# A change to a kernel

A Trainium2 kernel in raw Bass. Each change is traced through the code before it is run; then its result is given, and at the end why.

## The inputs

From the reference program:

~~~python
kernel_name = 'mk_vit_tower_d2_tok_img256_r4_1a9884'
~~~

The reference program's inputs, by name, type and shape:

~~~text
x: float32 [128, 128, 64, 3]
L0_tok_ln0_g: float32 [192]
L0_tok_ln0_b: float32 [192]
L0_tok_ln1_g: float32 [128]
L0_tok_ln1_b: float32 [128]
L0_tok_conv1_w: float32 [128, 128, 5, 3]
L0_tok_conv1_b: float32 [128]
L0_tok_conv2_w: float32 [128, 128, 5, 2]
L0_tok_conv2_b: float32 [128]
L0_tok_conv3_w: float32 [256, 128, 5, 2]
L0_tok_conv3_b: float32 [256]
L0_tok_out_w: float32 [128, 64]
L0_tok_out_b: float32 [64]
L0_attn_conv_w: float32 [64, 64, 5]
L0_attn_conv_b: float32 [64]
L0_attn_sqrt_beta: float32 [1, 1, 64]
L0_attn_ln_w: float32 [64]
L0_attn_ln_b: float32 [64]
L0_attn_q_w: float32 [64, 64]
L0_attn_q_b: float32 [64]
L0_attn_k_w: float32 [64, 64]
L0_attn_k_b: float32 [64]
L0_attn_v_w: float32 [64, 64]
L0_attn_v_b: float32 [64]
L0_attn_out_w: float32 [64, 64]
L0_attn_out_b: float32 [64]
L0_attn_gammas: float32 [8, 1, 1]
L0_ffn_router_w: float32 [8, 64]
L0_ffn_w1: float32 [8, 64, 64]
L0_ffn_b1: float32 [8, 64]
L0_ffn_w2: float32 [8, 64, 64]
L0_ffn_b2: float32 [8, 64]
L1_attn_W_Q: float32 [256, 64]
L1_attn_W_K: float32 [64, 64]
L1_attn_W_V: float32 [64, 64]
L1_attn_wq: float32 [4, 64]
L1_attn_wk: float32 [64]
L1_attn_wv: float32 [64]
L1_attn_Wg0: float32 [64, 128]
L1_attn_bg0: float32 [64]
L1_attn_Wg1: float32 [64, 128]
L1_attn_bg1: float32 [64]
L1_attn_Wout: float32 [64, 128]
L1_attn_bout: float32 [64]
L1_ffn_route_id: int32 [64]
L1_ffn_Wi: float32 [128, 64]
L1_ffn_bi: float32 [128]
L1_ffn_Wr: float32 [2, 16, 128, 128]
L1_ffn_br: float32 [2, 16, 128]
L1_ffn_Ws: float32 [2, 1, 128, 128]
L1_ffn_bs: float32 [2, 1, 128]
L1_ffn_Wo: float32 [64, 128]
L1_ffn_bo: float32 [64]
~~~

## The kernel

This version passes the check below. Parts that the changes do not touch are left out, as marked.

~~~python
from contextlib import ExitStack
import concourse.bass as bass
import numpy as np
from concourse import mybir
F32 = mybir.dt.float32
BF16 = mybir.dt.bfloat16
I32 = mybir.dt.int32
ALU = mybir.AluOpType
ACT = mybir.ActivationFunctionType
AX_X = mybir.AxisListType.X
B, T, J, D = 128, 128, 64, 64
PAIRS = B // 2
# ... lines 13 to 17 left out
NH1, C1, WIN, ROT = 4, 64, 16, 16
QB = 32
NBLK = 2 * T // QB
# ... lines 21 to 23 left out
def after(eng, sem, count):
    if isinstance(count, int) and count <= 0:
        return
    eng.wait_ge(sem, count)
def after_all(eng, carrier, *waits):
    for sem, n in waits:
        after(eng, sem, n)
    if any(not isinstance(n, int) for _, n in waits):
        carrier()
def each_pair(eng, depth, body, unroll=2):
    peel = max(unroll, -(-depth // unroll) * unroll)
    for t in range(peel):
        body(t, t % unroll, lambda d, t=t: 0 <= t - d)
    with eng.Fori(peel, PAIRS - unroll + 1, unroll) as i:
        for k in range(unroll):
            body(i + k if k else i, k, lambda d: True)
    for t in range(PAIRS, PAIRS + depth):
        body(t, t % unroll, lambda d, t=t: t - d < PAIRS)
def last(count):
    return min(count, PAIRS) if isinstance(count, int) else count
def tower(nc, a, out):
    ctx = ExitStack()
    with ctx:
        def sb(name, shape, dt=F32, c=ctx):
            return c.enter_context(nc.sbuf_tensor(name, shape, dt))
# ... lines 49 to 56 left out
        psum = ctx.enter_context(nc.psum_tensor("psum", [128, 8, 512], F32))
        h_all = sb("h_all", [128, PAIRS, 2, D])
        ident = sb("ident", [128, 128])
# ... lines 60 to 95 left out
        self.nc, self.a, self.out, self.sb, self.sem = nc, a, out, sb, sem
        self.psum, self.h_all, self.ident = psum, h_all, ident
def token_stage(st, c):
    nc, a, psum, h_all, ident = st.nc, st.a, st.psum, st.h_all, st.ident
    def sb(n, s, dt=F32):
        return st.sb(n, s, dt, c)
# ... lines 102 to 106 left out
    bias = sb("conv_bias", [128, 4])
    ln0 = sb("ln0", [128, 2, 3, J])
    ln1 = sb("ln1", [128, 2, 2, J])
# ... lines 110 to 128 left out
    stats = sb("stats_t", [128, 8, 6])
    mv = sb("mv_t", [128, 8, 2])
    lnv = sb("lnv_t", [128, 8])
    rstd = sb("rstd_t", [128, 8])
    p1, p2, p3, pT, pO = (psum[:, k] for k in range(5))
# ... lines 134 to 143 left out
    res_turned, resT_ready, projected, h_written = sem("res_turned"), sem("resT_ready"), sem("projected"), sem("h_written")
# ... lines 145 to 148 left out
    with nc.Block() as block:
        @block.sync
        def _(sp):
            for dst, src in consts:
                sp.dma_start(dst, src).then_inc(loaded, 16)
            def body(t, par, live):
                if live(0) and not (isinstance(t, int) and t >= PAIRS):
                    after(sp, scaled, t - 1)
                    sp.dma_start(xin[:, par], a["x"][bass.ds(2 * t, 2)].rearrange("g t k -> t g k")).then_inc(x_loaded[par], 16)
# ... lines 158 to 165 left out
        def _(dve):
            def carry():
# ... lines 168 to 175 left out
            def body(t, par, live):
                q = 1 - par
                last = None
                if live(0) and not (isinstance(t, int) and t >= PAIRS):
                    after(dve, x_loaded[par], (t // 2 + 1) * 16 if isinstance(t, int) else (t + (2 - par)) * 8)
                    for g in range(2):
                        last = dve.bn_stats(stats[:, g], xin[:, par, g])
                if live(2):
                    after(dve, act1, t - 1)
                    for g in range(2):
                        last = dve.bn_stats(stats[:, 2 + g], y1[:, par, :, g])
                if live(4):
                    after(dve, act2, t - 3)
                    for g in range(2):
                        last = dve.bn_stats(stats[:, 4 + g], y2[:, par, :, g])
                if live(6):
                    after(dve, act3, t - 5)
                    for g in range(2):
                        last = dve.bn_stats(stats[:, 6 + g], y3[:, par, g])
                if last is not None:
# ... lines 196 to 198 left out
                    for k in slots:
                        for g in (2 * k, 2 * k + 1):
                            last = dve.bn_aggr(mv[:, g], stats[:, g])
                    last.then_inc(var_ready, 1)
                    dve.wait_ge(var_ready, t + 1)
                    last = None
                    for k, (src, dst, gam) in enumerate(((xin[:, par].rearrange("p g (j w) -> p w g j", w=3), s0, ln0),
                                                         (y1[:, par], s1, ln0), (y2[:, par], s2, ln1))):
                        if k in slots:
                            for g in range(2):
                                last = dve.scalar_tensor_tensor(out=dst[:, :, g], in0=src[:, :, g], scalar=mv[:, 2 * k + g, 0:1],
# ... lines 210 to 220 left out
                    for k, (src, dst, gam) in enumerate(((s0, cin1, ln0), (s1, cin2, ln0), (s2, cin3, ln1))):
                        if k in slots:
                            for g in range(2):
                                last = dve.scalar_tensor_tensor(out=dst[:, par, :, g, 2:2 + J], in0=src[:, :, g], scalar=rstd[:, 2 * k + g:2 * k + g + 1],
                                                                in1=gam[:, 1], op0=ALU.mult, op1=ALU.add)
                    if 3 in slots:
                        after(dve, res_turned, t - 7)
                        for g in range(2):
                            last = dve.tensor_scalar(resn[:, par, g], y3[:, par, g].rearrange("p h j -> p (h j)"), mv[:, 6 + g, 0:1], rstd[:, 6 + g:7 + g],
# ... lines 230 to 238 left out
        def _(act):
            act.preload_act_table_set("natural_log_exp_and_others")
            act.wait_ge(loaded, 16 * len(consts))
            def body(t, par, live):
                q = 1 - par
                if live(6) if isinstance(t, int) and t >= PAIRS else True:
                    act.wait_ge(var_ready, t + 1)
                    act.activation(lnv[:], mv[:, :, 1], ACT.Ln, bias=EPS).then_inc(ln_done, 1)
                    act.wait_ge(ln_done, t + 1)
                    act.activation(rstd[:], lnv[:], ACT.Exp, scale=-0.5).then_inc(rstd_ready, 1)
                if live(1):
                    after(act, conv1_done, t)
                    after(act, normed, t - 0)
                    act.activation(y1[:, q], c1, ACT.Relu, bias=bias[:, 0:1]).then_inc(act1, 1)
                if live(3):
                    after(act, conv2_done, t - 2)
                    act.activation(y2[:, q], c2, ACT.Relu, bias=bias[:, 1:2]).then_inc(act2, 1)
                if live(7):
                    after(act, res_turned, t - 6)
                    after(act, projected, t - 8)
                    act.activation(resT[:, q].rearrange("p (s g t) -> p g s t", s=2, g=2),
                                   pT[:, 0:256].rearrange("p (g s t) -> p g s t", g=2, s=2), ACT.Copy).then_inc(resT_ready, 1)
                if live(5):
                    after(act, conv3_done, t - 4)
                    act.activation(y3[:, q, :, 0], c3[:, 0], ACT.Relu, bias=bias[:, 2:3])
                    act.activation(y3[:, q, :, 1], c3[:, 1], ACT.Relu, bias=bias[:, 3:4]).then_inc(act3, 1)
            each_pair(act, 8, body)
        @block.tensor
        def _(pe):
# ... lines 268 to 273 left out
            def body(t, par, live):
# ... lines 275 to 310 left out
def distance_attention_stage(st, c):
    nc, a, psum, h_all, ident = st.nc, st.a, st.psum, st.h_all, st.ident
    def sb(n, s, dt=F32):
        return st.sb("at_" + n, s, dt, c)
# ... lines 315 to 328 left out
    hcur = sb("hcur", [128, 2, D])
    xh = sb("xh", [128, 2, 128])
    xT = sb("xT", [65, 2, 4 + T])
    hidn = sb("hidn", [128, 2, 128])
    hT = sb("hT", [65, 2, T])
    QT = sb("QT", [128, 2, 2 * T])
    KT = sb("KT", [128, 2, 4, 2 * T])
# ... lines 336 to 346 left out
    stats, mv, lnv, rstd = sb("stats", [128, 4, 6]), sb("mv", [128, 4, 2]), sb("lnv", [128, 4]), sb("rstd", [128, 4])
    S2 = [psum[:, 3 * p:3 * p + 3].rearrange("p b n -> p (b n)") for p in range(2)]
    X, Y = psum[:, 6], psum[:, 7]
# ... lines 350 to 364 left out
    with nc.Block() as block:
# ... lines 366 to 378 left out
        def _(dve):
            def carry():
# ... lines 381 to 408 left out
            def body(t, par, live):
                p0, p1 = par % 2, 1 - par % 2
# ... lines 411 to 425 left out
                    dve.tensor_copy(hcur[:], h_all[:, bass.ds(t, 1)].rearrange("p u s d -> p (u s) d")).then_inc(s["h_copied"], 1)
# ... lines 427 to 484 left out
                if live(4):
                    after(dve, s["out_done"], t - 3)
                    hv = h_all[:, bass.ds(t - 4, 1)].rearrange("p u s d -> p (u s) d")
                    dve.tensor_tensor(hv, X[:, 0:128].rearrange("p (s d) -> p s d", s=2), hv, ALU.add).then_inc(s["h_written"], 1)
# ... lines 489 to 497 left out
        def _(act):
# ... lines 499 to 514 left out
            def body(t, par, live):
                p0, p1 = par % 2, 1 - par % 2
# ... lines 517 to 538 left out
                if live(1):
                    after(act, s["x1_ready"], t)
                    act.activation(E[:, p1], E[:, p1], ACT.Exp).then_inc(s["e1_ready"], 1)
                if live(0):
                    after(act, s["var2"], t + 1)
                    act.activation(lnv[:, 2:4], mv[:, 2:4, 1], ACT.Ln, bias=1e-12).then_inc(s["ln2"], 1)
                    after(act, s["ln2"], t + 1)
                    act.activation(rstd[:, 2:4], lnv[:, 2:4], ACT.Exp, scale=-0.5).then_inc(s["rstd2"], 1)
                if live(3):
                    turned(t, 2)
                if live(4):
                    after(act, s["a_turned"], t - 3)
                    act.activation(aT[0:64].rearrange("p s n -> p (s n)"), X[0:64, 0:256], ACT.Copy).then_inc(s["aT_ready"], 1)
                if live(3):
                    turned(t, 3)
                if live(0):
                    after(act, s["hid_turned"], t + 1)
                    act.activation(hT[0:64].rearrange("p g (s t) -> p s g t", s=2),
                                   X[0:64, 0:256].rearrange("p (s g t) -> p s g t", s=2, g=2), ACT.Copy).then_inc(s["hT_ready"], 1)
                    after(act, s["q_done"], t + 1)
                    after(act, s["s_done"], t)
                    act.activation(QT[:].rearrange("p s n -> p (s n)"), Y, ACT.Copy).then_inc(s["q_ready"], 1)
# ... lines 561 to 564 left out
                    ins.then_inc(s["k_ready"], 1)
# ... lines 566 to 568 left out
                if live(2):
                    after(act, s["x2_ready"], t - 1)
                    after(act, s["pt_turned"], (t - 2) * 4)
                    act.activation(P[:], E[:, p0], ACT.Exp).then_inc(s["p_ready"], 1)
            each_pair(act, 4, body, 4)
        @block.tensor
        def _(pe):
# ... lines 576 to 580 left out
            def turn(t, r):
                if r == 0:
                    after(pe, s["p_ready"], t - 2)
                    after(pe, s["k_ready"], last(t))
                else:
                    after(pe, s["pt_ready"], (t - 3) * 4 + r)
                for n in range(4):
                    h = 4 * (r % 2) + n
                    base = HALF * h if r < 2 else SL + T * h
                    i = pe.transpose(Y[:, 128 * n:128 * n + 128], P[:, base:base + 128], ident[:])
                i.then_inc(s["pt_turned"], 1)
            def body(t, par, live):
                p0 = par % 2
                if live(0):
# ... lines 595 to 598 left out
                    i.then_inc(s["x_turned"], 1)
# ... lines 600 to 632 left out
                if live(4):
# ... lines 634 to 637 left out
                    i.then_inc(s["out_done"], 1)
# ... lines 639 to 647 left out
                if live(3):
# ... lines 649 to 656 left out
                    i.then_inc(s["pv_done"], 1)
                if live(0):
# ... lines 659 to 669 left out
                    i.then_inc(s["s_done"], 1)
            each_pair(pe, 4, body, 4)
def mixture_stage(st, c):
    nc, a, psum, h_all, ident = st.nc, st.a, st.psum, st.h_all, st.ident
    def sb(n, s, dt=F32):
        return st.sb("moe_" + n, s, dt, c)
# ... lines 676 to 680 left out
    hcur, hnew = sb("hcur", [128, 2, D]), sb("hnew", [128, 2, D])
    tok = sb("tok", [128, 2, 128])
    tokT, xT = sb("tokT", [128, 2, 2 * T]), sb("xT", [128, 2 * T])
# ... lines 684 to 688 left out
    stats, mv, lnv, rstd = sb("stats", [128, 2, 6]), sb("mv", [128, 2, 2]), sb("lnv", [128, 2]), sb("rstd", [128, 2])
# ... lines 690 to 696 left out
    with nc.Block() as block:
# ... lines 698 to 702 left out
        def _(dve):
            def carry():
                dve.tensor_copy(scrap[:], ident[:, 0:1])
            dve.wait_ge(loaded, 16 * len(consts))
            def body(t, par, live):
                q = 1 - par
                if live(0):
                    dve.tensor_copy(hcur[:], h_all[:, bass.ds(t, 1)].rearrange("p u s d -> p (u s) d")).then_inc(s["h_copied"], 1)
# ... lines 711 to 713 left out
                    i.then_inc(s["stats1"], 1)
# ... lines 715 to 717 left out
                    i.then_inc(s["var1"], 1)
# ... lines 719 to 725 left out
                if live(0):
# ... lines 727 to 738 left out
                    i.then_inc(s["max_done"], 1)
# ... lines 740 to 743 left out
                    dve.tensor_tensor(d12[:], m8[:, :, 1], m8[:, :, 0], ALU.subtract).then_inc(s["d_done"], 1)
# ... lines 745 to 751 left out
                    dve.tensor_scalar(den[:], e12[:], 1.0, None, ALU.add).then_inc(s["den_done"], 1)
# ... lines 753 to 755 left out
                    dve.tensor_tensor(w12[:, 1], w12[:, 0], e12[:], ALU.mult).then_inc(s["w2_done"], 1)
# ... lines 757 to 762 left out
                    dve.tensor_tensor(tok[:, :, 96:96 + NEXP], eq[:, 0], eq[:, 1], ALU.add).then_inc(s["lg_ready2"], 1)
                if live(1):
                    after(dve, s["down_done"], t)
                    hv = h_all[:, bass.ds(t - 1, 1)].rearrange("p u s d -> p (u s) d")
                    dve.tensor_tensor(hv, pY[:, 0:128].rearrange("p (s d) -> p s d", s=2), hv, ALU.add).then_inc(s["h_written"], 1)
            each_pair(dve, 1, body)
        @block.scalar
        def _(act):
            act.wait_ge(loaded, 16 * len(consts))
            def body(t, par, live):
                q = 1 - par
                if live(0):
                    act.preload_act_table_set("natural_log_exp_and_others")
                    after(act, s["var1"], t + 1)
                    act.activation(lnv[:], mv[:, :, 1], ACT.Ln, bias=EPS).then_inc(s["ln1"], 1)
                    after(act, s["ln1"], t + 1)
                    act.activation(rstd[:], lnv[:], ACT.Exp, scale=-0.5).then_inc(s["rstd1"], 1)
                    after(act, s["t_turned"], t + 1)
                    act.activation(xT[:], pX[:, 0:256], ACT.Copy).then_inc(s["xT_ready"], 1)
                    after(act, s["d_done"], t + 1)
                    act.activation(e12[:], d12[:], ACT.Exp).then_inc(s["e_done"], 1)
                    after(act, s["w_turned"], t + 1)
                    act.activation(tokT[:, par], pW[:, 0:256], ACT.Copy).then_inc(s["tokT_ready"], 1)
                    after(act, s["up_done"], t + 1)
                    after(act, s["down_done"], t)
                    for k in range(2):
                        i = act.activation(G[:, 2 * k:2 * k + 2].rearrange("p e n -> p (e n)"), pH[:, k], ACT.Gelu)
                    i.then_inc(s["gelu_done"], 1)
            each_pair(act, 1, body)
        @block.tensor
        def _(pe):
            pe.wait_ge(loaded, 16 * len(consts))
            def body(t, par, live):
                q = 1 - par
                if live(0):
                    after(pe, s["t_ready"], t + 1)
                    after(pe, s["lg_ready"], t)
                    for k in range(2):
                        i = pe.transpose(pX[:, 128 * k:128 * k + 128], tok[:, k], ident[:])
                    i.then_inc(s["t_turned"], 1)
                if live(1):
                    after(pe, s["g_ready"], t)
                    after(pe, s["h_written"], t - 1)
# ... lines 806 to 811 left out
                if live(0):
                    after(pe, s["xT_ready"], t + 1)
                    for k in range(2):
                        i = pe.matmul(pX[:, 8 * k:8 * k + 8], xT[:, 128 * k:128 * k + 128], router[:], start=True, stop=True)
# ... lines 816 to 818 left out
                    for k in range(2):
                        i = pe.transpose(pW[:, 128 * k:128 * k + 128], tok[:, k], ident[:])
# ... lines 821 to 825 left out
                    i.then_inc(s["up_done"], 1)
                    for e in range(NP):
                        i = pe.matmul(pC[:, e // 2, 256 * (e % 2):256 * (e % 2) + 256], sel[:, e], tokT[:, par], start=True, stop=True)
                    i.then_inc(s["cb_done"], 1)
            each_pair(pe, 1, body)
def window_attention_stage(st, c):
    nc, a, psum, h_all, ident = st.nc, st.a, st.psum, st.h_all, st.ident
    def sb(n, s, dt=F32):
        return st.sb("wa_" + n, s, dt, c)
    def sem(n):
        return st.sem("wa_" + n)
    NG = NH1 + 2
    W = NG * C1
    PIECES = [(0, 0, 16, 0, 32), (1, 0, 0, 16, 48), (2, 0, 0, 48, 16), (2, 1, 16, 0, 32), (3, 1, 0, 16, 48)]
    wqkv, wn = sb("wqkv", [D, W]), sb("wn", [128, W])
    cosq, sinq = sb("cosq", [128, 2 * NG, 8]), sb("sinq", [128, 2 * NG, 8])
    coso, sino = sb("coso", [128, NBLK, 8]), sb("sino", [128, NBLK, 8])
    mask, identb = sb("mask", [128, NBLK * KW], BF16), sb("identb", [128, 128], BF16)
    wg, wo4 = sb("wg", [C1, NH1, 65]), sb("wo4", [64, 2, D])
# ... lines 845 to 851 stand in the diff
    mx, P0 = sb("mx", [128, NBLK]), sb("P0", [128, NBLK, KW])
    PZ, PT = sb("PZ", [128, len(PIECES), 2, 192]), sb("PT", [128, len(PIECES) * 2, 128])
    rs, os = sb("rs", [128, NBLK]), sb("os", [128, NBLK * C1 + 64])
    OT = sb("OT", [65, 2, NH1, 128])
    stats, mv, lnv, rstd = sb("stats", [128, 2, 6]), sb("mv", [128, 2, 2]), sb("lnv", [128, 2]), sb("rstd", [128, 2])
# ... lines 857 to 863 stand in the diff
    loaded, zeroed, fold, fold_mm = sem("loaded"), sem("zeroed"), sem("fold"), sem("fold_mm")
    consts = [(wqkv[:], a["w_qkv"]), (wn[:], a["w_norm"].partition_broadcast(128)), (cosq[:], a["c_cosq"]), (sinq[:], a["c_sinq"]),
              (coso[:], a["c_coso"]), (sino[:], a["c_sino"]), (sq[:, 0], a["c_maskw"]),
              (wg[:], a["w_g"]), (wo4[:], a["w_o"]), (mrow[:], a["w_bout"])]
    with nc.Block() as block:
        @block.sync
        def _(sp):
            for dst, src in consts:
                sp.dma_start(dst, src).then_inc(loaded, 16)
        @block.gpsimd
        def _(pool):
            for k, (buf, v) in enumerate(((x[:], 0.0), (qkv[:, :, :, W:W + 1], 1.0), (KT[:], 0.0), (PZ[:], 0.0), (os[:], 0.0), (OT[64:65], 1.0))):
                pool.memset(buf, v).then_inc(zeroed, 1)
                pool.wait_ge(zeroed, k + 1)
        @block.vector
        def _(dve):
            def carry():
                dve.tensor_copy(scrap[:], ident[:, 0:1])
            dve.wait_ge(loaded, 16 * len(consts))
            dve.wait_ge(zeroed, 6)
            dve.tensor_copy(mask[:], sq[:, 0]).then_inc(fold, 1)
# ... lines 885 to 971 stand in the diff
            act.wait_ge(loaded, 16 * len(consts))
# ... lines 973 to 1020 stand in the diff
            pe.wait_ge(zeroed, 6)
            for h in range(NH1):
# ... lines 1023 to 1092 stand in the diff
        return st.sb("rf_" + n, s, dt, c)
    def sem(n):
        return st.sem("rf_" + n)
    wi, ws, wo = sb("wi", [D, HID]), sb("ws", [128, 2, HID + 1]), sb("wo", [HID, D])
    bi, bo, ones = sb("bi", [HID, 1]), sb("bo", [1, D]), sb("ones", [1, 128])
    eye = sb("eye", [128, 2, HID + 1])
    ri, rf, rv, rw, rx = sb("ri", [1, PAIRS], I32), sb("rf", [1, PAIRS]), sb("rv", [1, PAIRS]), sb("rw", [1, PAIRS]), sb("rx", [1, PAIRS], I32)
    wsel, weff = sb("wsel", [128, 2, 2, HID + 1]), sb("weff", [128, 2, 2, HID + 1])
    hcur, x, xT = sb("hcur", [128, 2, D]), sb("x", [128, 2, 128]), sb("xT", [D, 2 * T])
    H1, H2, H3 = sb("H1", [HID, 2, 2 * T]), sb("H2", [HID, 2 * T]), sb("H3", [HID, 2 * T])
    fin = sb("fin", [128, 2, 2, D])
    stats, mv, lnv, rstd = sb("stats", [128, 2, 6]), sb("mv", [128, 2, 2]), sb("lnv", [128, 2]), sb("rstd", [128, 2])
    scrap = sb("scrap", [128, 1])
    pX, pA, pB, pC, pO = (psum[:, k] for k in range(5))
    names = """h_copied stats1 var1 ln1 rstd1 x_ready x_turned xT_ready in_done H1_ready l1_done H2_ready l2_done H3_ready
               out_done fin_ready weff_ready""".split()
    s = {n: sem(n) for n in names}
    loaded, zeroed, fold = sem("loaded"), sem("zeroed"), sem("fold")
    w_loaded, stored = [sem("w_loaded0"), sem("w_loaded1")], [sem("stored0"), sem("stored1")]
    consts = [(wi[:], a["r_wi"]), (ws[:], a["r_ws"]), (wo[:], a["r_wo"]), (bi[:], a["r_bi"]), (bo[:], a["r_bo"]), (eye[:], a["c_eye"]), (ri[:], a["r_route"])]
    def count16(t, par):
        return (t // 2 + 1) * 16 if isinstance(t, int) else (t + (2 - par)) * 8
    with nc.Block() as block:
        @block.sync
        def _(sp):
# ... lines 1118 to 1120 left out
            def body(t, par, live):
                q = 1 - par
                if live(0):
                    after(sp, s["weff_ready"], t - 1)
                    n = sp.value_load(rx[0:1, bass.ds(t, 1)], min_val=0, max_val=NRT)
                    sp.dma_start(wsel[:, par].rearrange("p l n -> p (l n)"), a["r_wr"][bass.ds(n, 1)].rearrange("e p n -> (e p) n")).then_inc(w_loaded[par], 16)
            each_pair(sp, 0, body)
        @block.gpsimd
        def _(pool):
# ... lines 1130 to 1133 left out
            def body(t, par, live):
                after(pool, s["fin_ready"], t + 1)
                for g in range(2):
                    pool.dma_start(out[bass.ds(2 * t + g, 1)].rearrange("b (s t) d -> t (b s) d", s=2), fin[64 * g:64 * g + 64, par]).then_inc(stored[par], 16)
            each_pair(pool, 0, body)
# ... lines 1139 to 1141 left out
        def _(dve):
            def carry():
                dve.tensor_copy(scrap[:], ident[:, 0:1])
# ... lines 1145 to 1154 left out
            link(dve.tensor_tensor(rv[:], rv[:], rw[:], ALU.mult))
            link(dve.scalar_tensor_tensor(out=rf[:], in0=rf[:], scalar=float(-NRT), in1=rv[:], op0=ALU.add, op1=ALU.mult))
            link(dve.tensor_scalar(rx[:], rf[:], float(NRT), None, ALU.add))
            link(dve.tensor_tensor(ws[:], ws[:], eye[:], ALU.add))
            def body(t, par, live):
                q = 1 - par
                if live(0):
                    after(dve, w_loaded[par], count16(t, par))
                    after(dve, s["H3_ready"], t - 1)
                    dve.tensor_tensor(weff[:, par], wsel[:, par], ws[:], ALU.add).then_inc(s["weff_ready"], 1)
                    after(dve, s["x_ready"], t)
                    dve.tensor_copy(hcur[:], h_all[:, bass.ds(t, 1)].rearrange("p u s d -> p (u s) d")).then_inc(s["h_copied"], 1)
                    after(dve, s["h_copied"], t + 1)
                    for k in range(2):
                        i = dve.bn_stats(stats[:, k], hcur[:, k])
                    i.then_inc(s["stats1"], 1)
                    after_all(dve, carry, (s["stats1"], t + 1))
                    for k in range(2):
                        i = dve.bn_aggr(mv[:, k], stats[:, k])
                    i.then_inc(s["var1"], 1)
# ... lines 1175 to 1178 left out
                    i.then_inc(s["x_ready"], 1)
                if live(2):
# ... lines 1181 to 1183 left out
                    dve.tensor_tensor(fin[:, par], pO[:, 0:128].rearrange("p (s d) -> p s d", s=2),
                                      h_all[:, bass.ds(t - 2, 1)].rearrange("p u s d -> p (u s) d"), ALU.add).then_inc(s["fin_ready"], 1)
            each_pair(dve, 2, body)
        @block.scalar
        def _(act):
            act.preload_act_table_set("natural_log_exp_and_others")
            act.wait_ge(loaded, 16 * len(consts))
            def body(t, par, live):
                q = 1 - par
                if live(0):
                    after(act, s["var1"], t + 1)
                    act.activation(lnv[:], mv[:, :, 1], ACT.Ln, bias=EPS).then_inc(s["ln1"], 1)
                    after(act, s["ln1"], t + 1)
                    act.activation(rstd[:], lnv[:], ACT.Exp, scale=-0.5).then_inc(s["rstd1"], 1)
                if live(1):
                    after(act, s["l1_done"], t)
                    act.activation(H2[:], pB[:, 0:256], ACT.Relu, bias=weff[:, q, 0, HID:HID + 1]).then_inc(s["H2_ready"], 1)
                if live(0):
                    after(act, s["x_turned"], t + 1)
                    act.activation(xT[:], pX[0:64, 0:256], ACT.Copy).then_inc(s["xT_ready"], 1)
                if live(1):
                    after(act, s["l2_done"], t)
                    after(act, s["out_done"], t - 1)
                    act.activation(H3[:], pC[:, 0:256], ACT.Relu, bias=weff[:, q, 1, HID:HID + 1]).then_inc(s["H3_ready"], 1)
                if live(0):
                    after(act, s["in_done"], t + 1)
                    act.activation(H1[:, par], pA[:, 0:256], ACT.Relu, bias=bi[:]).then_inc(s["H1_ready"], 1)
            each_pair(act, 2, body)
        @block.tensor
        def _(pe):
            pe.wait_ge(loaded, 16 * len(consts))
            pe.wait_ge(zeroed, 2)
            def body(t, par, live):
                q = 1 - par
                if live(1):
                    after(pe, s["H1_ready"], t)
                    after(pe, s["weff_ready"], t)
                    pe.matmul(pB[:, 0:256], weff[:, q, 0, 0:HID], H1[:, q], start=True, stop=True).then_inc(s["l1_done"], 1)
                if live(0):
                    after(pe, s["x_ready"], t + 1)
                    for k in range(2):
                        i = pe.transpose(pX[:, 128 * k:128 * k + 128], x[:, k], ident[:])
                    i.then_inc(s["x_turned"], 1)
                if live(1):
                    after(pe, s["H2_ready"], t)
                    pe.matmul(pC[:, 0:256], weff[:, q, 1, 0:HID], H2[:], start=True, stop=True).then_inc(s["l2_done"], 1)
                if live(0):
                    after(pe, s["xT_ready"], t + 1)
                    pe.matmul(pA[:, 0:256], wi[:], xT[:], start=True, stop=True).then_inc(s["in_done"], 1)
                if live(1):
                    after(pe, s["H3_ready"], t)
                    after(pe, s["fin_ready"], t - 1)
                    for k in range(2):
                        pe.matmul(pO[:, 64 * k:64 * k + 64], H3[:, 128 * k:128 * k + 128], wo[:], start=True, stop=False)
                        i = pe.matmul(pO[:, 64 * k:64 * k + 64], ones[:], bo[:], start=False, stop=True)
                    i.then_inc(s["out_done"], 1)
            each_pair(pe, 2, body)
def _host_constants(i):
# ... lines 1242 to 1271 left out
    both = np.concatenate([np.tile(low, (2, H0)), np.tile(high, (2, H0))], axis=1)
# ... lines 1273 to 1306 left out
    to = (p % QB)[:, None] + (64 * (n // 4) + QB * (n % 2))[None]
# ... lines 1308 to 1354 left out
~~~

## The check

Each version is built for the chip and then run in the instruction-level simulator with its race detector on. The run must end, and the outputs must be finite and agree with the reference within bounds. A version can fail by a data race, a semaphore race, a deadlock, NaN or inf, wrong values, a read of memory that it has not written, or a refusal by the build. The simulator fills memory that was never written with NaN and refuses most reads of bytes that still belong to an earlier tile. The race detector takes semaphore waits and drains, with what follows from them, as order. Queue order serves between TensorE's matmuls and transposes, except in the row-tile case below; on another engine it does not order a compute instruction's write after an earlier compute instruction's read, whatever the distance. It also counts as data races, when nothing orders them, two engines on one PSUM bank and 32-partition quadrant, reads included; two matmuls from different row tiles of one tiling mode into one bank and quadrant; and two Pool instructions in which different Q7 cores both read or both write the same 16 partitions, the cores being counted from each operand's start partition. A wait on an engine's compute instruction covers its earlier compute instructions. Most reads of SBUF or PSUM bytes last written under another tensor's name are refused, padding included.

## Change 1, to the kernel above

~~~diff
--- before.py
+++ after.py
@@ -845,7 +845,7 @@
     mrow, mw = sb("mrow", [65, NH1, D]), sb("mw", [65, NH1, D])
     hcur, x, xT = sb("hcur", [128, 2, D]), sb("x", [128, 2, 128]), sb("xT", [D, 2 * T])
     sq, ms, lnms, rn = sb("sq", [128, 2, W]), sb("ms", [128, 2 * NG]), sb("lnms", [128, 2 * NG]), sb("rn", [128, 2 * NG])
-    qkv = sb("qkv", [128, 2, 2, W + 1])
+    qkv = sb("qkv", [128, 4, 2, W + 1])
     rt = [sb(f"rt{i}", [128, 2 * NG, 8]) for i in range(4)]
     ro = [sb(f"ro{i}", [128, NBLK, 8]) for i in range(4)]
     QT, KT = sb("QT", [C1, NBLK, NH1, QB]), sb("KT", [C1, 2, WIN + T])
@@ -857,7 +857,7 @@
     scrap = sb("scrap", [128, 1])
     p0, pQ, p3, pP, pO = psum[:, 0], psum[:, 1:3], psum[:, 3], psum[:, 4:6], psum[:, 6:8]
     osb = os[:, 0:NBLK * C1].rearrange("p (n c) -> p n c", n=NBLK)
-    names = """h_copied stats1 var1 ln1 rstd1 x_ready x_turned xT_ready qkv_done sq_done ms_done lnms_done rn_done n_done w_done
+    names = """h_copied stats1 var1 ln1 rstd1 x_ready x_turned xT_ready qkv_done raw_ready sq_done ms_done lnms_done rn_done n_done w_done
                r_done rope_ready q_turned k_turned q_ready k_ready s_done max_done p0_ready pz_ready p_turned p_ready pv_done
                rs_done os_done ro_done os_ready o_turned OT_ready out_done h_written""".split()
     s = {n: sem(n) for n in names}
@@ -885,87 +885,93 @@
             dve.tensor_copy(identb[:], ident[:]).then_inc(fold, 1)
             dve.wait_ge(fold_mm, 1)
             dve.tensor_tensor(mw[:], p0[0:65, 0:256].rearrange("p (h d) -> p h d", h=NH1), mrow[:], ALU.add).then_inc(fold, 1)
-            def rotate(v, cos, sin, tmp, sign, sem_mul, sem_out, n):
+            def products(v, cos, sin, tmp):
                 x1, x2 = v[:, :, C1 - ROT:C1:2], v[:, :, C1 - ROT + 1:C1:2]
-                for o, (u, w) in zip(tmp, ((x1, cos), (x2, sin), (x1, sin), (x2, cos))):
-                    i = dve.tensor_tensor(o[:], u, w[:], ALU.mult)
-                i.then_inc(sem_mul, 1)
-                after(dve, sem_mul, n)
-                dve.tensor_tensor(x1, tmp[0][:], tmp[1][:], ALU.subtract if sign > 0 else ALU.add)
-                i = dve.tensor_tensor(x2, tmp[3][:], tmp[2][:], ALU.add if sign > 0 else ALU.subtract)
-                i.then_inc(sem_out, 1)
-            def body(t, par, live):
-                q = 1 - par
-                if live(2):
-                    after(dve, s["pv_done"], t - 1)
+                for o, (u, m) in zip(tmp, ((x1, cos), (x2, sin), (x1, sin), (x2, cos))):
+                    i = dve.tensor_tensor(o, u, m, ALU.mult)
+                return i
+            def body(t, par, live):
+                def to(d):
+                    return last(t + 1 - d if d < 1 else t - (d - 1) if d > 1 else t)
+                v = qkv[:, (par - 1) % 4]
+                if live(0):
+                    after(dve, s["x_ready"], to(1))
+                    dve.tensor_copy(hcur[:], h_all[:, bass.ds(t, 1)].rearrange("p u s d -> p (u s) d")).then_inc(s["h_copied"], 1)
+                if live(5):
+                    after(dve, s["pv_done"], to(5))
                     for k in range(2):
                         i = dve.reciprocal(rs[:, 4 * k:4 * k + 4], pO[:, k, 0:260].rearrange("p (n e) -> p n e", e=65)[:, :, 64])
                     i.then_inc(s["rs_done"], 1)
-                    after(dve, s["rs_done"], t - 1)
-                    after(dve, s["o_turned"], t - 2)
+                if live(0):
+                    after(dve, s["h_copied"], to(0))
+                    for k in range(2):
+                        i = dve.bn_stats(stats[:, k], hcur[:, k])
+                    i.then_inc(s["stats1"], 1)
+                if live(5):
+                    after(dve, s["rs_done"], to(5))
+                    after(dve, s["o_turned"], to(6))
                     for k in range(2):
                         i = dve.tensor_tensor(osb[:, 4 * k:4 * k + 4], pO[:, k, 0:260].rearrange("p (n e) -> p n e", e=65)[:, :, 0:64],
                                               rs[:, 4 * k:4 * k + 4].unsqueeze(2).to_broadcast([128, 4, C1]), ALU.mult)
                     i.then_inc(s["os_done"], 1)
-                    after(dve, s["os_done"], t - 1)
-                    rotate(osb, coso, sino, ro, -1, s["ro_done"], s["os_ready"], t - 1)
-                if live(0):
-                    dve.tensor_copy(hcur[:], h_all[:, bass.ds(t, 1)].rearrange("p u s d -> p (u s) d")).then_inc(s["h_copied"], 1)
-                    after(dve, s["h_copied"], t + 1)
-                    for k in range(2):
-                        i = dve.bn_stats(stats[:, k], hcur[:, k])
-                    i.then_inc(s["stats1"], 1)
-                    after_all(dve, carry, (s["stats1"], t + 1))
+                if live(0):
+                    after_all(dve, carry, (s["stats1"], to(0)))
                     for k in range(2):
                         i = dve.bn_aggr(mv[:, k], stats[:, k])
                     i.then_inc(s["var1"], 1)
                 if live(1):
-                    after(dve, s["s_done"], t)
+                    after(dve, s["sq_done"], to(1))
+                    dve.tensor_reduce(ms[:], sq[:].rearrange("p k (g c) -> p (k g) c", c=C1), AX_X, ALU.add).then_inc(s["ms_done"], 1)
+                if live(5):
+                    after(dve, s["os_done"], to(5))
+                    products(osb, coso[:], sino[:], [o[:] for o in ro]).then_inc(s["ro_done"], 1)
+                if live(0):
+                    after(dve, s["rstd1"], to(0))
+                    after(dve, s["x_turned"], to(1))
+                    for k in range(2):
+                        i = dve.tensor_scalar(x[:, k, 0:D], hcur[:, k], mv[:, k, 0:1], rstd[:, k:k + 1], ALU.subtract, ALU.mult)
+                    i.then_inc(s["x_ready"], 1)
+                if live(5):
+                    after(dve, s["ro_done"], to(5))
+                    dve.tensor_tensor(osb[:, :, C1 - ROT:C1:2], ro[0][:], ro[1][:], ALU.add)
+                    dve.tensor_tensor(osb[:, :, C1 - ROT + 1:C1:2], ro[3][:], ro[2][:], ALU.subtract).then_inc(s["os_ready"], 1)
+                if live(3):
+                    after(dve, s["s_done"], to(3))
                     sc = p3[:, 0:NBLK * KW].rearrange("p (n k) -> p n k", n=NBLK)
                     dve.tensor_reduce(mx[:], sc, AX_X, ALU.max).then_inc(s["max_done"], 1)
-                    after(dve, s["max_done"], t)
-                    after(dve, s["pz_ready"], t - 1)
+                if live(1):
+                    after(dve, s["rn_done"], to(1))
+                    for k in range(2):
+                        vk = v[:, k, 0:W].rearrange("p (g c) -> p g c", g=NG)
+                        i = dve.tensor_tensor(vk, vk, rn[:, NG * k:NG * k + NG].unsqueeze(2).to_broadcast([128, NG, C1]), ALU.mult)
+                    i.then_inc(s["n_done"], 1)
+                if live(3):
+                    after(dve, s["max_done"], to(3))
+                    after(dve, s["pz_ready"], to(4))
                     dve.tensor_tensor(P0[:], sc, mx[:].unsqueeze(2).to_broadcast([128, NBLK, KW]), ALU.subtract).then_inc(s["p0_ready"], 1)
-                if live(0):
-                    after(dve, s["rstd1"], t + 1)
-                    after(dve, s["x_turned"], t)
-                    for k in range(2):
-                        i = dve.tensor_scalar(x[:, k, 0:D], hcur[:, k], mv[:, k, 0:1], rstd[:, k:k + 1], ALU.subtract, ALU.mult)
-                    i.then_inc(s["x_ready"], 1)
-                    after(dve, s["sq_done"], t + 1)
-                    dve.tensor_reduce(ms[:], sq[:].rearrange("p k (g c) -> p (k g) c", c=C1), AX_X, ALU.add).then_inc(s["ms_done"], 1)
-                if live(2):
-                    after(dve, s["out_done"], t - 1)
-                    hv = h_all[:, bass.ds(t - 2, 1)].rearrange("p u s d -> p (u s) d")
-                    dve.tensor_tensor(hv, p0[:, 0:128].rearrange("p (s d) -> p s d", s=2), hv, ALU.add).then_inc(s["h_written"], 1)
-                if live(0):
-                    after(dve, s["rn_done"], t + 1)
-                    after(dve, s["pv_done"], t - 1)
-                    v = qkv[:, par]
-                    for k in range(2):
-                        i = dve.tensor_tensor(v[:, k, 0:W].rearrange("p (g c) -> p g c", g=NG), pQ[:, k, 0:W].rearrange("p (g c) -> p g c", g=NG),
-                                              rn[:, NG * k:NG * k + NG].unsqueeze(2).to_broadcast([128, NG, C1]), ALU.mult)
-                    i.then_inc(s["n_done"], 1)
-                    after(dve, s["n_done"], t + 1)
+                if live(1):
+                    after(dve, s["n_done"], to(1))
                     for k in range(2):
                         i = dve.tensor_tensor(v[:, k, 0:W], v[:, k, 0:W], wn[:], ALU.mult)
                     i.then_inc(s["w_done"], 1)
-                    after(dve, s["w_done"], t + 1)
+                    after(dve, s["w_done"], to(1))
                     for k in range(2):
                         g = slice(NG * k, NG * k + NG)
-                        vk = v[:, k, 0:W].rearrange("p (g c) -> p g c", g=NG)
-                        x1, x2 = vk[:, :, C1 - ROT:C1:2], vk[:, :, C1 - ROT + 1:C1:2]
-                        for o, (u, w) in zip(rt, ((x1, cosq), (x2, sinq), (x1, sinq), (x2, cosq))):
-                            i = dve.tensor_tensor(o[:, g], u, w[:, g], ALU.mult)
+                        i = products(v[:, k, 0:W].rearrange("p (g c) -> p g c", g=NG), cosq[:, g], sinq[:, g], [o[:, g] for o in rt])
                     i.then_inc(s["r_done"], 1)
-                    after(dve, s["r_done"], t + 1)
+                if live(6):
+                    after(dve, s["out_done"], to(6))
+                    hv = h_all[:, bass.ds(t - 6, 1)].rearrange("p u s d -> p (u s) d")
+                    dve.tensor_tensor(hv, p0[:, 0:128].rearrange("p (s d) -> p s d", s=2), hv, ALU.add).then_inc(s["h_written"], 1)
+                if live(1):
+                    after(dve, s["r_done"], to(1))
                     for k in range(2):
                         g = slice(NG * k, NG * k + NG)
                         vk = v[:, k, 0:W].rearrange("p (g c) -> p g c", g=NG)
                         dve.tensor_tensor(vk[:, :, C1 - ROT:C1:2], rt[0][:, g], rt[1][:, g], ALU.subtract)
                         i = dve.tensor_tensor(vk[:, :, C1 - ROT + 1:C1:2], rt[2][:, g], rt[3][:, g], ALU.add)
                     i.then_inc(s["rope_ready"], 1)
-            each_pair(dve, 2, body)
+            each_pair(dve, 6, body, 4)
         @block.scalar
         def _(act):
             act.preload_act_table_set("natural_log_exp_and_others")
@@ -973,48 +979,58 @@
             act.wait_ge(zeroed, 6)
             act.wait_ge(fold, 2)
             def body(t, par, live):
-                if live(0):
-                    after(act, s["var1"], t + 1)
+                def to(d):
+                    return last(t + 1 - d if d < 1 else t - (d - 1) if d > 1 else t)
+                if live(1):
+                    after(act, s["raw_ready"], to(1))
+                    after(act, s["ms_done"], to(2))
+                    act.activation(sq[:], qkv[:, (par - 1) % 4, :, 0:W], ACT.Square).then_inc(s["sq_done"], 1)
+                if live(0):
+                    after(act, s["var1"], to(0))
                     act.activation(lnv[:], mv[:, :, 1], ACT.Ln, bias=EPS).then_inc(s["ln1"], 1)
-                    after(act, s["ln1"], t + 1)
+                    after(act, s["ln1"], to(0))
                     act.activation(rstd[:], lnv[:], ACT.Exp, scale=-0.5).then_inc(s["rstd1"], 1)
-                if live(1):
-                    after(act, s["p0_ready"], t)
-                    after(act, s["p_turned"], (t - 1) * 3)
+                if live(6):
+                    after(act, s["o_turned"], to(6))
+                    after(act, s["out_done"], to(7))
+                    for k in range(2):
+                        i = act.activation(OT[0:64, k].rearrange("p h (n q) -> p n h q", n=4), pP[0:64, k].rearrange("p (n h q) -> p n h q", n=4, h=NH1), ACT.Copy)
+                    i.then_inc(s["OT_ready"], 1)
+                if live(1):
+                    after(act, s["ms_done"], to(1))
+                    act.activation(lnms[:], ms[:], ACT.Ln, bias=1e-8, scale=1.0 / C1).then_inc(s["lnms_done"], 1)
+                if live(0):
+                    after(act, s["x_turned"], to(0))
+                    act.activation(xT[:], p0[0:64, 0:256], ACT.Copy).then_inc(s["xT_ready"], 1)
+                if live(1):
+                    after(act, s["lnms_done"], to(1))
+                    act.activation(rn[:], lnms[:], ACT.Exp, scale=-0.5).then_inc(s["rn_done"], 1)
+                if live(2):
+                    after(act, s["q_turned"], to(2))
+                    after(act, s["s_done"], to(3))
+                    for k in range(2):
+                        i = act.activation(QT[:, 4 * k:4 * k + 4].rearrange("p n h q -> p h n q"), pQ[0:64, k].rearrange("p (h n q) -> p h n q", h=NH1, n=4), ACT.Copy)
+                    i.then_inc(s["q_ready"], 1)
+                    after(act, s["k_turned"], to(2))
+                    act.activation(KT[:, :, WIN:].rearrange("p g (k t) -> p k g t", k=2), p0[0:64, 0:256].rearrange("p (k g t) -> p k g t", k=2, g=2), ACT.Copy)\
+                       .then_inc(s["k_ready"], 1)
+                if live(4):
+                    for r in range(3):
+                        after(act, s["p_turned"], (t - 4) * 3 + r + 1)
+                        n = 4 if r < 2 else 2
+                        act.activation(PT[:, 4 * r:4 * r + n].rearrange("p m n -> p (m n)"), pP[:, r % 2, 0:128 * n], ACT.Copy).then_inc(s["p_ready"], 1)
+                if live(3):
+                    after(act, s["p0_ready"], to(3))
+                    after(act, s["p_turned"], (t - 3) * 3)
                     for n, (kind, _, w0, k0, w) in enumerate(PIECES):
                         b = 4 * (kind // 2) + kind % 2
                         i = act.activation(PZ[:, n, :, k0:k0 + w], P0[:, b:b + 3:2, w0:w0 + w], ACT.Exp, scale=C1 ** -0.5)
                     i.then_inc(s["pz_ready"], 1)
                 if live(0):
-                    after(act, s["x_turned"], t + 1)
-                    act.activation(xT[:], p0[0:64, 0:256], ACT.Copy).then_inc(s["xT_ready"], 1)
-                if live(2):
-                    after(act, s["o_turned"], t - 1)
-                    for k in range(2):
-                        i = act.activation(OT[0:64, k].rearrange("p h (n q) -> p n h q", n=4), pP[0:64, k].rearrange("p (n h q) -> p n h q", n=4, h=NH1), ACT.Copy)
-                    i.then_inc(s["OT_ready"], 1)
-                if live(0):
-                    after(act, s["qkv_done"], t + 1)
-                    for k in range(2):
-                        i = act.activation(sq[:, k], pQ[:, k, 0:W], ACT.Square)
-                    i.then_inc(s["sq_done"], 1)
-                    after(act, s["ms_done"], t + 1)
-                    act.activation(lnms[:], ms[:], ACT.Ln, bias=1e-8, scale=1.0 / C1).then_inc(s["lnms_done"], 1)
-                    after(act, s["lnms_done"], t + 1)
-                    act.activation(rn[:], lnms[:], ACT.Exp, scale=-0.5).then_inc(s["rn_done"], 1)
-                    after(act, s["q_turned"], t + 1)
-                    for k in range(2):
-                        i = act.activation(QT[:, 4 * k:4 * k + 4].rearrange("p n h q -> p h n q"), pQ[0:64, k].rearrange("p (h n q) -> p h n q", h=NH1, n=4), ACT.Copy)
-                    i.then_inc(s["q_ready"], 1)
-                    after(act, s["k_turned"], t + 1)
-                    act.activation(KT[:, :, WIN:].rearrange("p g (k t) -> p k g t", k=2), p3[0:64, 0:256].rearrange("p (k g t) -> p k g t", k=2, g=2), ACT.Copy)\
-                       .then_inc(s["k_ready"], 1)
-                if live(1):
-                    for r in range(3):
-                        after(act, s["p_turned"], (t - 1) * 3 + r + 1)
-                        w = 4 if r < 2 else 2
-                        act.activation(PT[:, 4 * r:4 * r + w].rearrange("p m n -> p (m n)"), pP[:, r % 2, 0:128 * w], ACT.Copy).then_inc(s["p_ready"], 1)
-            each_pair(act, 2, body)
+                    after(act, s["qkv_done"], to(0))
+                    after(act, s["pv_done"], to(4))
+                    act.activation(qkv[:, par, :, 0:W], pQ[:, :, 0:W], ACT.Copy).then_inc(s["raw_ready"], 1)
+            each_pair(act, 6, body, 4)
         @block.tensor
         def _(pe):
             pe.wait_ge(loaded, 16 * len(consts))
@@ -1023,70 +1039,79 @@
                 i = pe.matmul(p0[0:65, 64 * h:64 * h + 64], wg[:, h], wo4[:, h // 2], start=True, stop=True)
             i.then_inc(fold_mm, 1)
             pe.wait_ge(fold, 3)
-            def body(t, par, live):
-                q = 1 - par
-                if live(1):
-                    after(pe, s["q_ready"], t)
-                    after(pe, s["k_ready"], t)
+            def turn(t, rounds):
+                for r in rounds:
+                    for m in range(4 * r, min(4 * r + 4, 10)):
+                        i = pe.transpose(pP[:, r % 2, 128 * (m % 4):128 * (m % 4) + 128], PZ[:, m // 2].rearrange("p g n -> p (g n)")[:, 128 * (m % 2):128 * (m % 2) + 128], ident[:])
+                    i.then_inc(s["p_turned"], 1)
+            def body(t, par, live):
+                def to(d):
+                    return last(t + 1 - d if d < 1 else t - (d - 1) if d > 1 else t)
+                if live(6):
+                    after(pe, s["os_ready"], to(6))
+                    after(pe, s["p_ready"], 3 * to(5))
+                    for n in range(NBLK):
+                        i = pe.transpose(pP[:, n // 4, 128 * (n % 4):128 * (n % 4) + 128], os[:, C1 * n:C1 * n + 128], ident[:])
+                    i.then_inc(s["o_turned"], 1)
+                if live(3):
+                    after(pe, s["k_ready"], to(3))
+                    after(pe, s["p0_ready"], to(4))
                     pe.matmul(p3[:, 0:NBLK * KW], identb[:], mask[:], start=True, stop=False, skip_group_check=True)
                     for n in range(NBLK):
                         k, g, b = n // 4, n // 2 % 2, n % 2
                         i = pe.matmul(p3[:, KW * n:KW * n + KW], QT[:, n].rearrange("p h q -> p (h q)"), KT[:, g, 64 * k + 32 * b:64 * k + 32 * b + KW],
                                       start=False, stop=True, skip_group_check=True)
                     i.then_inc(s["s_done"], 1)
-                if live(0):
-                    after(pe, s["x_ready"], t + 1)
-                    after(pe, s["h_written"], t - 2)
+                if live(2):
+                    after(pe, s["rope_ready"], to(2))
+                    after(pe, s["raw_ready"], to(1))
+                    for k in range(2):
+                        for h in range(NH1):
+                            i = pe.transpose(pQ[:, k, 128 * h:128 * h + 128], qkv[:, (par - 2) % 4, k, 64 * h:64 * h + 128], ident[:])
+                    i.then_inc(s["q_turned"], 1)
+                if live(0):
+                    after(pe, s["x_ready"], to(0))
+                    after(pe, s["h_written"], to(7))
                     for k in range(2):
                         i = pe.transpose(p0[:, 128 * k:128 * k + 128], x[:, k], ident[:])
                     i.then_inc(s["x_turned"], 1)
+                if live(4):
+                    after(pe, s["pz_ready"], to(4))
+                    after(pe, s["OT_ready"], to(6))
+                    turn(t, (0, 1))
                 if live(2):
-                    after(pe, s["os_ready"], t - 1)
-                    after(pe, s["p_ready"], (t - 2) * 3 + 3)
-                    for n in range(NBLK):
-                        i = pe.transpose(pP[:, n // 4, 128 * (n % 4):128 * (n % 4) + 128], os[:, C1 * n:C1 * n + 128], ident[:])
-                    i.then_inc(s["o_turned"], 1)
-                if live(0):
-                    after(pe, s["xT_ready"], t + 1)
-                    after(pe, s["q_ready"], t)
+                    after(pe, s["xT_ready"], to(0))
+                    after(pe, s["h_written"], to(7))
+                    for k in range(2):
+                        i = pe.transpose(p0[:, 128 * k:128 * k + 128], qkv[:, (par - 2) % 4, k, 256:384], ident[:])
+                    i.then_inc(s["k_turned"], 1)
+                if live(0):
+                    after(pe, s["xT_ready"], to(0))
+                    after(pe, s["q_ready"], to(2))
                     for k in range(2):
                         i = pe.matmul(pQ[:, k, 0:W], xT[:, 128 * k:128 * k + 128], wqkv[:], start=True, stop=True)
                     i.then_inc(s["qkv_done"], 1)
-                if live(2):
-                    after(pe, s["OT_ready"], t - 1)
+                if live(4):
+                    after(pe, s["p_ready"], (t - 4) * 3 + 1)
+                    turn(t, (2,))
+                if live(6):
+                    after(pe, s["OT_ready"], to(6))
+                    after(pe, s["k_ready"], to(2))
                     for k in range(2):
                         for h in range(NH1):
                             i = pe.matmul(p0[:, 64 * k:64 * k + 64], OT[:, k, h], mw[:, h], start=h == 0, stop=h == NH1 - 1)
                     i.then_inc(s["out_done"], 1)
-                if live(0):
-                    after(pe, s["rope_ready"], t + 1)
-                    for k in range(2):
-                        for h in range(NH1):
-                            i = pe.transpose(pQ[:, k, 128 * h:128 * h + 128], qkv[:, par, k, 64 * h:64 * h + 128], ident[:])
-                    i.then_inc(s["q_turned"], 1)
-                    after(pe, s["p0_ready"], t)
-                    for k in range(2):
-                        i = pe.transpose(p3[:, 128 * k:128 * k + 128], qkv[:, par, k, 256:384], ident[:])
-                    i.then_inc(s["k_turned"], 1)
-                if live(1):
-                    after(pe, s["pz_ready"], t)
-                    if live(2):
-                        after(pe, s["OT_ready"], t - 1)
-                    for r in range(3):
-                        if r == 2:
-                            after(pe, s["p_ready"], (t - 1) * 3 + 1)
-                        for m in range(4 * r, min(4 * r + 4, 10)):
-                            i = pe.transpose(pP[:, r % 2, 128 * (m % 4):128 * (m % 4) + 128], PZ[:, m // 2].rearrange("p g n -> p (g n)")[:, 128 * (m % 2):128 * (m % 2) + 128], ident[:])
-                        i.then_inc(s["p_turned"], 1)
-                    after(pe, s["p_ready"], (t - 1) * 3 + 3)
+                if live(4):
+                    after(pe, s["p_ready"], (t - 4) * 3 + 3)
+                    after(pe, s["os_done"], to(5))
                     for n in range(NBLK):
                         kind, g = 2 * (n // 4) + n % 2, n // 2 % 2
                         mine = [(m, p[1]) for m, p in enumerate(PIECES) if p[0] == kind]
                         for j, (m, k) in enumerate(mine):
-                            i = pe.matmul(pO[:, n // 4, 65 * (n % 4):65 * (n % 4) + 65], PT[:, 2 * m + g], qkv[:, q, k, 320:385],
+                            i = pe.matmul(pO[:, n // 4, 65 * (n % 4):65 * (n % 4) + 65], PT[:, 2 * m + g], qkv[:, par, k, 320:385],
                                           start=j == 0, stop=j == len(mine) - 1)
                     i.then_inc(s["pv_done"], 1)
-            each_pair(pe, 2, body)
+            each_pair(pe, 6, body, 4)
 def routed_stage(st, c):
     nc, a, psum, h_all, ident, out = st.nc, st.a, st.psum, st.h_all, st.ident, st.out
     def sb(n, s, dt=F32):
~~~

### Trace

1. Hunks in the diff's order.
- `qkv` grows from 2 to 4 slots of [2, W+1].
- `raw_ready` joins `names`.
- DVE body: `rotate` becomes `products`, stages spread to `live(0)`, `live(1)`, `live(3)`, `live(5)`, `live(6)`, with depth 6 and unroll 4. It touches `rs`, `os`, `ro`, `stats`, `mv`, `ms`, `x`, `mx`, `P0`, `qkv`, `rt`, `h_all`, and banks p0, p3 and pO.
- ACT body: new copy pQ to `qkv`, Square now from SBUF, K read from p0 instead of p3, and exp, PT and OT moved.
- PE body: `turn` added, K transposes into p0, scores at `live(3)`, PT and PV at `live(4)`, output at `live(6)`.

2. Trip counts. `each_pair(.., 6, body, 4)` gives peel = max(4, 8) = 8. Bodies 0..7 are static, the Fori covers 8..63, and the tail is t = 64..69 with `live(d)` = t-d < 64. `to(d)` is t+1-d for every d, capped at 64 for integers, so it counts pair t-d as finished. `last` here is the module function. No name in this body hides it.

3. Do the `qkv` slots line up? Pair t is written at `par`, read at `(par - 1) % 4` and `(par - 2) % 4`, and PV of pair t-4 reads `par` again. The raw copy waits `pv_done` to(4) = t-3, so pair t-4 is finished before its slot is rewritten. At t=8, slot 0 is rewritten after pv_done 5, which covers pair 4. The memset of `qkv[:, :, :, W:W+1]` reaches all four slots, so column 384 holds 1.0 everywhere. Growth is 6160 bytes per partition, in a stage whose visible buffers stay far below the limit.

4. Bank pair pQ. Q transposes of pair t-2 wait `raw_ready` ≥ t, so the copy of pair t-1 has left. The projection waits `q_ready` ≥ t-1. At t=1 there is no `live(2)` block, so is the copy of pair 0 ordered before the projection of pair 1? The projection waits `xT_ready` ≥ 2. ACT issues that xT copy after body 0's raw copy, and a wait on it covers earlier ACT work. That orders t=1.

5. DVE temporaries. `rt` is rewritten in body t after body t-1's rope reads. The `n_done` wait before `w_done` names a DVE instruction issued after those reads, so they are covered. `ro` is rewritten after `o_turned` ≥ t-5, which PE raised only after `os_ready` ≥ t-5. `stats` and `mv` are behind `x_ready` ≥ t and `rstd1`. `ms` is safe because body t-1 already waited `rn_done` ≥ t-1. `mx` is safe since `s_done` ≥ t-2 follows PE's `p0_ready` ≥ t-3.

6. Bank p3 has only the scores as writer and DVE as reader. `p0_ready` to(4) = t-3 precedes the next group. QT and KT are rewritten after `s_done` ≥ t-2. pO: PV waits `os_done` ≥ t-4, and DVE's read of pair t-5 is finished then.

7. Bank pair pP. `turn(t, (0, 1))` waits `OT_ready` ≥ t-5, and the `os` transposes wait `p_ready` ≥ 3(t-4). Round 2 returns to bank 4 after p_ready 3(t-4)+1. At t=5 the OT wait is empty, but PV in body 4 waited p_ready 3, which holds all PT copies of pair 0. In the tail, output matmuls of body t-1 waited `OT_ready` ≥ t-6 before the next `os` transposes. PT and OT rewrites stand behind a later PE increment and `out_done` ≥ t-6.

8. Can the order of blocks deadlock? In body t DVE gives `x_ready` after `rstd1`. PE then gives `x_turned`, ACT gives xT, rn and QT, and PE's K transposes and round 0 let PT proceed. `out_done` ≥ t-5 follows round 2. DVE's `pv_done` ≥ t-4 is from PE body t-1. Every wait points to an earlier block or body, and no cycle appears.

9. Bank p0 in the steady state has three PE writers: x transposes, K transposes and output matmuls. DVE reads the output of pair t-6 in body t, under `after(dve, s["out_done"], to(6))`, and increments `h_written`. PE protects that read by `after(pe, s["h_written"], to(7))`, standing before the x transposes (`live(0)`) and the K transposes (`live(2)`). In body 63 both run, the value is 57, and pair 56's read is finished before p0 is written. Bodies 64 and 65 still have the K block, with 58 and 59.

10. What protects p0 in body 66? `live(0)` and `live(2)` are both false there, since 66-2 is not below 64. Neither `h_written` wait is issued. The output block has only these:
`after(pe, s["OT_ready"], to(6))` = 61 and `after(pe, s["k_ready"], to(2))` = 64.
It then writes `p0[:, 64 * k:64 * k + 64]` for pair 60. The previous content is pair 59's output, written in PE body 65 and read by DVE body 65 in `dve.tensor_tensor(hv, p0[:, 0:128]...)`, which raises `h_written` to 60.

11. Does another chain carry that DVE read to PE? OT_ready 61 follows o_turned 61, which follows os_ready 61. That increment comes from DVE body 65's last osb write, issued earlier in the body than the p0 read. `out_done` ≥ 60 on the ACT side shows only that PE wrote. The score block of body 66 waits `p0_ready` ≥ 63, the P0 subtraction of DVE body 65, again ahead of the `live(6)` read. pz_ready 63 rests on the same subtraction. The p_ready values of body 66 come from ACT copies that wait only on `p_turned`. The exp of body 65 precedes those from ACT body 66 (187 to 189) and again gives p0_ready 63; 186 is raised before that exp.

12. The first later DVE event that PE waits for is `os_done` ≥ 62, made in DVE body 66 after the read. That wait stands in PE's PV block, behind the output matmul. So PE's write of bank 0 in body 66 and DVE's read of the same bank and same columns have no order. Bodies 67, 68 and 69 repeat it: os_ready of body t-1 always comes before that body's p0 read. In body 69, os_ready 64 is from DVE body 68 and the read of pair 62 comes after it.

13. Is this only a shared-bank matter? The same columns 0:128 are overwritten, so a late DVE read could also take pair 60's values. The Trainium skill page on PSUM states that TensorE writing while VectorE reads one bank and quadrant is a collision, not arbitrated. The check counts it whatever the timing in one run.

14. Operand legality: the ACT copy reads `pQ[:, :, 0:W]`, a PSUM read with partitions from dim 0, and writes SBUF. Square reads fp32 SBUF. Neither raises an objection.

15. Weighing: slots, pQ, p3, pP, pO and the temporaries are ordered in peel, middle and tail. The tail's output matmul into p0 loses both `h_written` waits from t=66 on, and no other chain replaces them. The forecast is a data race on PSUM bank 0 between PE and DVE, first at body 66, with no earlier fault found.

Verdict before the run: it fails with a data race (chance of passing: 5 in 100).

### Result

The version failed with a data race.

~~~text
PsumBankConflict: PSUM bank conflict (core 0): PE WRITE(psum) and the earlier DVE READ(psum) both use PSUM bank 0, partitions 0-31, and nothing orders them: the earlier instruction is DVE instruction #8596 and engine PE is only synchronized with DVE instructions through #8595.
Prior Instruction I-4732 : DVE TensorTensor wait:S[wa_out_done]>=60 out=[dt.float32@h_all_set+7552:[[8192, 128], [1, 128]]] in=[dt.float32@psum_set:[[4096, 128], [1, 128]], dt.float32@h_all_set+7552:[[8192, 128], [1, 128]]] op=AluOpType.add  update:S[wa_h_written]++1
Current Instruction I-6191 :  PE Matmult wait:S[wa_k_ready]>=64 out=[dt.float32@psum_set:[[4096, 128], [1, 64]]] in=[dt.float32@wa_mw_set:[[256, 65], [1, 64]], dt.float32@wa_OT_set:[[1024, 65], [1, 128]]] start_tensor_calc=True stop_tensor_calc=False tile_size=(128, 128) tile_position=(0, 0) 
~~~

## Trying a fix

Steps 10 to 12 found this fault. I-6191 is the output matmul of PE body 66, with its `wa_k_ready` wait at 64; I-4732, DVE #8596, reads pair 59's p0 under `wa_out_done` 60. The output block must wait for `h_written` itself, covering bodies 66 to 69.

~~~diff
--- before.py
+++ after.py
@@ -1098,4 +1098,5 @@
                     after(pe, s["OT_ready"], to(6))
                     after(pe, s["k_ready"], to(2))
+                    after(pe, s["h_written"], to(7))
                     for k in range(2):
                         for h in range(NH1):
~~~

In bodies 66 to 69 the new wait asks for 60 to 63, each raised by the previous DVE body after its p0 read, so the overwrite is ordered. That DVE body needs only `out_done` from PE's previous body, hence no cycle. Earlier bodies already carry the same count. No space is added. The remaining risk is a later fault that this one hid; the other tail waits appear sufficient. Chance of passing: 93 in 100.

The patched version passed the check.

The run confirms that the added wait removes the conflict and that no further fault shows; it was a simulator run, not one on a chip. The patch cures the fault. The fix forecast's "needs only `out_done` from PE's previous body" is false: DVE body 65 also waits `o_turned` ≥ 60 and `s_done` ≥ 63 from PE body 65. No cycle follows, since PE issues all of these before the new wait of body 66. Given up is just the unsafe drain overlap; up to body 65 the wait repeats one already met.

## Why change 1 failed

The deciding rule is in the check and the Trainium skill page on PSUM: two engines on one bank and quadrant need order, and the chip does not arbitrate.

In the original kernel the output block had no `h_written` wait either. There `os_ready` ≥ t-1 came from DVE body t, so it followed the read in body t-1. After change 1 the `os_ready` that PE body t waits for comes from DVE body t-1, ahead of that body's read.

On the chip, accesses that overlap in time would raise `PSUM_COLLISION` and could give wrong values (not run).

The trace in hindsight. The forecast was right. Steps 10 to 12 decided it, and they hold: from body 66 on, both `h_written` waits are gone, and the DVE increments that PE does wait for precede the read. The pass of the patched version supports, in the simulator, the closed doubts on slots, pQ, p3, pP, pO and deadlock. The repeats in bodies 67 to 69 follow from the code, but no message names them. Step 3's remark on space had no full sum behind it; the run shows that the build accepted it.

To carry over. When a pipeline is deepened and blocks move between stages, check in the drain bodies that every PSUM writer is still ordered, by its own wait or through another chain, after the other engine's previous read of its bank and quadrant, since a wait kept under another block's `live` condition vanishes there. Check also whether an increment that once followed the read now comes before it.
